# Pool-engine ordering in the attention set-up, and replication of the softmax bias rows across a head group

A Trainium2 kernel in raw Bass, reviewed for correctness before it was run.

## The reference

~~~python
import numpy as np
import jax
import jax.numpy as jnp
def _softmax(x, axis=-1):
    return jax.nn.softmax(x, axis=axis)
def _gelu(x):
    return jax.nn.gelu(x, approximate=True)
def _silu(x):
    return jax.nn.silu(x)
def _sigmoid(x):
    return jax.nn.sigmoid(x)
def _layernorm(x, axis=-1, eps=1e-05):
    m = jnp.mean(x, axis=axis, keepdims=True)
    v = jnp.var(x, axis=axis, keepdims=True)
    return (x - m) / jnp.sqrt(v + eps)
def _scatter_add(tgt, idx, src, axis=0):
    return tgt.at[idx].add(src)
def _segment_sum(src, seg, n):
    return jax.ops.segment_sum(src, seg, n)
kernel_name = 'mk_macaron_d1_jaxref_r4_919872'
def setup_inputs(seed: int=0):
    np.random.seed(seed)
    _w = jnp.asarray
    def _L0_attn_setup():
        import jax, jax.numpy as jnp
        import numpy as np
        D_MODEL = 512
        N_HEADS = 16
        D_HEAD = D_MODEL // N_HEADS
        B, S = (2, 512)
        EPS = 1e-05
        def _mhsa(X, ln_g, ln_b, Wq, bq, Wk, bk, Wv, bv, Wo, bo):
            n_ctx = X.shape[-2]
            mu = jnp.mean(X, axis=-1, keepdims=True)
            var = jnp.mean(jnp.square(X - mu), axis=-1, keepdims=True)
            Xn = (X - mu) * jax.lax.rsqrt(var + EPS) * ln_g + ln_b
            def split_heads(t):
                return t.reshape(t.shape[:-1] + (N_HEADS, D_HEAD)).swapaxes(-2, -3)
            Q = split_heads(Xn @ Wq + bq)
            K = split_heads(Xn @ Wk + bk)
            V = split_heads(Xn @ Wv + bv)
            scores = jnp.einsum('bhqd,bhkd->bhqk', Q, K) / jnp.sqrt(jnp.float32(D_HEAD))
            causal = jnp.tril(jnp.ones((n_ctx, n_ctx), dtype=bool))
            scores = jnp.where(causal, scores, jnp.float32(-jnp.inf))
            A = jax.nn.softmax(scores, axis=-1)
            AV = jnp.einsum('bhqk,bhkd->bhqd', A, V)
            AV = AV.swapaxes(-2, -3).reshape(X.shape[:-1] + (D_MODEL,))
            return AV @ Wo + bo
        key = jax.random.key(seed)
        ks = jax.random.split(key, 10)
        sd = 1.0 / np.sqrt(D_MODEL)
        inp = {'X': jax.random.normal(ks[0], (B, S, D_MODEL), dtype=jnp.float32), 'ln_g': jnp.ones((D_MODEL,), jnp.float32), 'ln_b': jnp.zeros((D_MODEL,), jnp.float32), 'Wq': jax.random.uniform(ks[1], (D_MODEL, D_MODEL), jnp.float32, -sd, sd), 'bq': jax.random.uniform(ks[2], (D_MODEL,), jnp.float32, -sd, sd), 'Wk': jax.random.uniform(ks[3], (D_MODEL, D_MODEL), jnp.float32, -sd, sd), 'bk': jax.random.uniform(ks[4], (D_MODEL,), jnp.float32, -sd, sd), 'Wv': jax.random.uniform(ks[5], (D_MODEL, D_MODEL), jnp.float32, -sd, sd), 'bv': jax.random.uniform(ks[6], (D_MODEL,), jnp.float32, -sd, sd), 'Wo': jax.random.uniform(ks[7], (D_MODEL, D_MODEL), jnp.float32, -sd, sd), 'bo': jax.random.uniform(ks[8], (D_MODEL,), jnp.float32, -sd, sd)}
        return inp
    _L0_attn_in = _L0_attn_setup()
    def _L0_ffn_setup():
        import jax, jax.numpy as jnp
        import numpy as np
        _FP4_LUT = jnp.array([0.0, 0.5, 1.0, 1.5, 2.0, 3.0, 4.0, 6.0, -0.0, -0.5, -1.0, -1.5, -2.0, -3.0, -4.0, -6.0], dtype=jnp.float32)
        GROUP_SIZE = 128
        EPS = 1e-06
        def _dequant_fp4(packed_i32, scales_f16, group_size):
            out_f, in_p = packed_i32.shape
            w = packed_i32.astype(jnp.uint32)
            shifts = jnp.arange(8, dtype=jnp.uint32) * 4
            nib = w[:, :, None] >> shifts & jnp.uint32(15)
            vals = _FP4_LUT[nib.astype(jnp.int32)].reshape(out_f, in_p * 8)
            s = scales_f16.astype(jnp.float32).T
            s_full = jnp.repeat(s, group_size, axis=1)
            return vals * s_full
        key = jax.random.key(seed)
        k1, k2, k3, k4, k5 = jax.random.split(key, 5)
        B, S, H, I = (4, 512, 512, 1408)
        x = jax.random.normal(k1, (B, S, H), dtype=jnp.float32)
        gate_up_packed = jax.random.randint(k2, (2 * I, H // 8), 0, 2147483647, dtype=jnp.int32)
        gate_up_scales = jax.random.uniform(k3, (H // GROUP_SIZE, 2 * I), dtype=jnp.float32).astype(jnp.float16)
        down_packed = jax.random.randint(k4, (H, I // 8), 0, 2147483647, dtype=jnp.int32)
        down_scales = jax.random.uniform(k5, (I // GROUP_SIZE, H), dtype=jnp.float32).astype(jnp.float16)
        return {'x': x, 'gate_up_packed': gate_up_packed, 'gate_up_scales': gate_up_scales, 'down_packed': down_packed, 'down_scales': down_scales}
    _L0_ffn_in = _L0_ffn_setup()
    _d = {'L0_attn_X': _L0_attn_in['X'], 'L0_attn_ln_g': _L0_attn_in['ln_g'], 'L0_attn_ln_b': _L0_attn_in['ln_b'], 'L0_attn_Wq': _L0_attn_in['Wq'], 'L0_attn_bq': _L0_attn_in['bq'], 'L0_attn_Wk': _L0_attn_in['Wk'], 'L0_attn_bk': _L0_attn_in['bk'], 'L0_attn_Wv': _L0_attn_in['Wv'], 'L0_attn_bv': _L0_attn_in['bv'], 'L0_attn_Wo': _L0_attn_in['Wo'], 'L0_attn_bo': _L0_attn_in['bo'], 'L0_ffn_gate_up_packed': _L0_ffn_in['gate_up_packed'], 'L0_ffn_gate_up_scales': _L0_ffn_in['gate_up_scales'], 'L0_ffn_down_packed': _L0_ffn_in['down_packed'], 'L0_ffn_down_scales': _L0_ffn_in['down_scales']}
    _x0 = _d['L0_attn_X']
    _d['L0_attn_X'] = jax.random.normal(jax.random.fold_in(jax.random.key(seed), 1), (2, 2048, 512), dtype=_x0.dtype)
    del _x0
    return _d
def reference(L0_attn_X, L0_attn_ln_g, L0_attn_ln_b, L0_attn_Wq, L0_attn_bq, L0_attn_Wk, L0_attn_bk, L0_attn_Wv, L0_attn_bv, L0_attn_Wo, L0_attn_bo, L0_ffn_gate_up_packed, L0_ffn_gate_up_scales, L0_ffn_down_packed, L0_ffn_down_scales):
    def _L0_attn_ref(X, ln_g, ln_b, Wq, bq, Wk, bk, Wv, bv, Wo, bo):
        import jax, jax.numpy as jnp
        import numpy as np
        D_MODEL = 512
        N_HEADS = 16
        D_HEAD = D_MODEL // N_HEADS
        B, S = (2, 512)
        EPS = 1e-05
        def _mhsa(X, ln_g, ln_b, Wq, bq, Wk, bk, Wv, bv, Wo, bo):
            n_ctx = X.shape[-2]
            mu = jnp.mean(X, axis=-1, keepdims=True)
            var = jnp.mean(jnp.square(X - mu), axis=-1, keepdims=True)
            Xn = (X - mu) * jax.lax.rsqrt(var + EPS) * ln_g + ln_b
            def split_heads(t):
                return t.reshape(t.shape[:-1] + (N_HEADS, D_HEAD)).swapaxes(-2, -3)
            Q = split_heads(Xn @ Wq + bq)
            K = split_heads(Xn @ Wk + bk)
            V = split_heads(Xn @ Wv + bv)
            scores = jnp.einsum('bhqd,bhkd->bhqk', Q, K) / jnp.sqrt(jnp.float32(D_HEAD))
            causal = jnp.tril(jnp.ones((n_ctx, n_ctx), dtype=bool))
            scores = jnp.where(causal, scores, jnp.float32(-jnp.inf))
            A = jax.nn.softmax(scores, axis=-1)
            AV = jnp.einsum('bhqk,bhkd->bhqd', A, V)
            AV = AV.swapaxes(-2, -3).reshape(X.shape[:-1] + (D_MODEL,))
            return AV @ Wo + bo
        return _mhsa(X, ln_g, ln_b, Wq, bq, Wk, bk, Wv, bv, Wo, bo)
    def _L0_ffn_ref(x, gate_up_packed, gate_up_scales, down_packed, down_scales):
        import jax, jax.numpy as jnp
        import numpy as np
        _FP4_LUT = jnp.array([0.0, 0.5, 1.0, 1.5, 2.0, 3.0, 4.0, 6.0, -0.0, -0.5, -1.0, -1.5, -2.0, -3.0, -4.0, -6.0], dtype=jnp.float32)
        GROUP_SIZE = 128
        EPS = 1e-06
        def _dequant_fp4(packed_i32, scales_f16, group_size):
            out_f, in_p = packed_i32.shape
            w = packed_i32.astype(jnp.uint32)
            shifts = jnp.arange(8, dtype=jnp.uint32) * 4
            nib = w[:, :, None] >> shifts & jnp.uint32(15)
            vals = _FP4_LUT[nib.astype(jnp.int32)].reshape(out_f, in_p * 8)
            s = scales_f16.astype(jnp.float32).T
            s_full = jnp.repeat(s, group_size, axis=1)
            return vals * s_full
        I = gate_up_packed.shape[0] // 2
        w_gu = _dequant_fp4(gate_up_packed, gate_up_scales, GROUP_SIZE)
        w_down = _dequant_fp4(down_packed, down_scales, GROUP_SIZE)
        gate_up = jnp.einsum('bsh,oh->bso', x, w_gu)
        gate, up = (gate_up[..., :I], gate_up[..., I:])
        h = jax.nn.silu(gate) * up
        y = jnp.einsum('bsi,hi->bsh', h, w_down)
        rms = jnp.sqrt(jnp.mean(y * y, axis=-1, keepdims=True) + EPS)
        return y / rms
    x = L0_attn_X
    x = x + 0.5 * _L0_ffn_ref(_layernorm(x, axis=-1), L0_ffn_gate_up_packed, L0_ffn_gate_up_scales, L0_ffn_down_packed, L0_ffn_down_scales)
    x = x + _L0_attn_ref(_layernorm(x, axis=-1), L0_attn_ln_g, L0_attn_ln_b, L0_attn_Wq, L0_attn_bq, L0_attn_Wk, L0_attn_bk, L0_attn_Wv, L0_attn_bv, L0_attn_Wo, L0_attn_bo)
    x = x + 0.5 * _L0_ffn_ref(_layernorm(x, axis=-1), L0_ffn_gate_up_packed, L0_ffn_gate_up_scales, L0_ffn_down_packed, L0_ffn_down_scales)
    return x
_drawn_inputs = setup_inputs
def setup_inputs(seed=0):
    import zlib
    import numpy as np
    out = dict(_drawn_inputs(seed))
    spreads = {'L0_attn_ln_g': (1.0, 0.6), 'L0_attn_ln_b': (0.0, 0.291)}
    factors = {'L0_attn_Wq': 6.877,
     'L0_attn_bq': 8.0,
     'L0_attn_Wk': 6.891,
     'L0_attn_bk': 8.0,
     'L0_attn_bv': 4.349,
     'L0_attn_bo': 2.689}
    for name, (base, spread) in spreads.items():
        noise = np.random.default_rng([zlib.crc32(name.encode()), seed]).standard_normal(out[name].shape)
        drawn = base * np.exp(spread * noise) if base else spread * noise
        out[name] = jnp.asarray(drawn.astype(out[name].dtype))
    for name, factor in factors.items():
        out[name] = (out[name] * factor).astype(out[name].dtype)
    return out
~~~

## The kernel before

This version failed with a data race:

~~~text
RaceCondition: Serialization hazard (Pool instruction with Q7 core 0 writing SBUF partitions 96-111 then Pool instruction with Q7 core 6 writing SBUF partitions 96-111): the earlier instruction is Pool instruction #116 and engine Pool is only synchronized with Pool instructions through #115 when the current instruction issues; two Q7 cores both reading, or both writing, the same 16 SBUF partitions at the same time can corrupt data and hang the Pool engine (seen on trn2 hardware). Make the Pool engine wait for the earlier instruction's completion before it issues the current one.
Earlier instruction:
I-27973 :  PL TensorScalarAffineSelect out=[dt.float16@sb86_134_set+786432:[[8192, 32], [1, 8192]]] in=[R[Pool_val_1065353216_27974], dt.float16@sb86_134_set+786432:[[8192, 32], [1, 8192]]] base=-4 pattern=[[-1, 4], [0, 2048]] channel_multiplier=1 compare_op=AluOpType.not_equal fill_value=nan  update:S[pool4]++1
Current instruction:
I-27976 :  PL Memset out=[dt.float16@sb96_144_set:[[128, 128], [1, 128]]] mode=Const constant=0  update:S[pool4]++1
~~~

~~~python
import concourse.bass as bass
import concourse.mybir as mybir
F32 = mybir.dt.float32
F32R = mybir.dt.float32r
F16 = mybir.dt.float16
BF16 = mybir.dt.bfloat16
I32 = mybir.dt.int32
U16 = mybir.dt.uint16
ALU = mybir.AluOpType
ACT = mybir.ActivationFunctionType
AX = mybir.AxisListType
B, S, D, H, DH = 2, 2048, 512, 16, 32
T = B * S
I = 1408
IC = I // 128
KC = D // 128
NT = T // 512
J = 128.0
SC = float(1.0 / (32.0 ** 0.5))
NEG = -1.0e30
BASE = 16512
class Lane:
    def __init__(self, nc, name):
        self.nc, self.name = nc, name
        self.items, self.seen = [], {}
        self.phase = 0
        self.fresh()
    def fresh(self):
        self.sem = self.nc.alloc_semaphore(f"{self.name}{self.phase}")
        self.key = f"{self.name}{self.phase}"
        self.phase += 1
        self.n = 0
    def need(self, *toks):
        for t in toks:
            if t is None:
                continue
            key, sem, value = t
            if self.seen.get(key, 0) >= value:
                continue
            self.seen[key] = value
            self.items.append(lambda e, sem=sem, value=value: e.wait_ge(sem, value))
    def do(self, fn, *toks, sig=True):
        self.need(*toks)
        if not sig:
            self.items.append(fn)
            return None
        self.n += 1
        sem = self.sem
        self.items.append(lambda e: fn(e).then_inc(sem, 1))
        return (self.key, sem, self.n)
    def last(self):
        return (self.key, self.sem, self.n) if self.n else None
    def run(self, e):
        for f in self.items:
            f(e)
class Dma:
    N = 32
    def __init__(self, nc, sp):
        self.sp = sp
        self.sems = [nc.alloc_semaphore(f"dma{i}") for i in range(self.N)]
        self.count = [0] * self.N
        self.i = 0
    def go(self, dst, src, *toks):
        k = self.i % self.N
        self.i += 1
        sem = self.sems[k]
        if self.count[k]:
            self.sp.need((f"dma{k}", sem, self.count[k]))
        self.count[k] += 16
        self.sp.need(*toks)
        self.sp.items.append(lambda e: e.dma_start(dst, src).then_inc(sem, 16))
        return (f"dma{k}", sem, self.count[k])
    def all(self):
        return [(f"dma{k}", self.sems[k], c) for k, c in enumerate(self.count) if c]
class Prog:
    def __init__(self, nc, a):
        self.nc, self.a = nc, a
        self.pe, self.dve, self.act = Lane(nc, "pe"), Lane(nc, "dve"), Lane(nc, "act")
        self.pool, self.sp = Lane(nc, "pool"), Lane(nc, "sp")
        self.lanes = [self.pe, self.dve, self.act, self.pool, self.sp]
        self.dma = Dma(nc, self.sp)
        self.nuid = 0
    def at(self, shape, dt, off):
        self.nuid += 1
        return self.nc.alloc_sbuf_tensor_at(f"sb{self.nuid}", list(shape), dt, offset=BASE + off)
    def barrier(self):
        toks = [ln.last() for ln in self.lanes] + self.dma.all()
        for ln in self.lanes:
            ln.need(*toks)
        for ln in self.lanes:
            ln.fresh()
    def mm(self, out, l, r, st, sp, *toks, sig=False):
        return self.pe.do(lambda e: e.matmul(out, l, r, start=st, stop=sp), *toks, sig=sig)
    def tr(self, out, x, ident, *toks, sig=False):
        return self.pe.do(lambda e: e.transpose(out, x, ident), *toks, sig=sig)
    def af(self, out, x, func, *toks, **kw):
        return self.act.do(lambda e: e.activation(out, x, func, **kw), *toks)
    def tt(self, ln, out, x, y, op, *toks):
        return ln.do(lambda e: e.tensor_tensor(out, x, y, op), *toks)
    def ts(self, ln, out, x, s1, s2, op0, op1, *toks):
        if op1 is None:
            return ln.do(lambda e: e.tensor_scalar(out, x, s1, None, op0), *toks)
        return ln.do(lambda e: e.tensor_scalar(out, x, s1, s2, op0, op1), *toks)
    def stt(self, out, x, s, y, op0, op1, *toks):
        return self.dve.do(lambda e: e.scalar_tensor_tensor(out, x, s, y, op0, op1), *toks)
    def cp(self, ln, out, x, *toks):
        return ln.do(lambda e: e.tensor_copy(out, x), *toks)
    def rsqrt(self, out, x, scale, eps, mult, w, *toks):
        v, g, t = w[:, 0, :], w[:, 1, :], w[:, 2, :]
        d = self.dve
        k = self.ts(d, v, x, scale, eps, ALU.mult, ALU.add, *toks)
        k = self.ts(d, t.bitcast(I32), v.bitcast(I32), 1, None, ALU.logical_shift_right, None, k)
        k = self.ts(d, g.bitcast(I32), t.bitcast(I32), -1.0, float(0x5F3759DF), ALU.mult, ALU.add, k)
        for n in range(4):
            k = self.tt(d, t, g, g, ALU.mult, k)
            k = self.tt(d, t, t, v, ALU.mult, k)
            k = self.ts(d, t, t, -0.5, 1.5, ALU.mult, ALU.add, k)
            k = self.tt(d, out if n == 3 and mult == 1.0 else g, g, t, ALU.mult, k)
        if mult != 1.0:
            k = self.ts(d, out, g, mult, None, ALU.mult, None, k)
        return k
def constants(p):
    o = 0
    def take(shape, dt, size):
        nonlocal o
        t = p.at(shape, dt, o)
        o += (size + 31) // 32 * 32
        return t
    p.idf = take([128, 128], F32, 512)
    p.idh = take([128, 128], F16, 256)
    p.idb = take([128, 128], BF16, 256)
    p.mS = take([128, 128], BF16, 256)
    p.mT = take([128, 128], BF16, 256)
    p.ones = take([128, 32], F32, 128)
    p.st = take([128, 4, 6], F32, 96)
    p.mv = take([128, 4, 2], F32, 32)
    p.rs = take([128, 4], F32, 32)
    p.w4 = take([128, 3, 4], F32, 48)
    p.ss = take([128, 4], F32, 32)
    p.r4 = take([128, 4], F32, 32)
    p.w5 = take([128, 3, 4], F32, 48)
    p.st2 = take([128, 4, 6], F32, 96)
    p.mv2 = take([128, 4, 2], F32, 32)
    p.rs2 = take([128, 4], F32, 32)
    p.bias = take([128, 4, 4], F32, 64)
    p.bvb = take([128, 512], F32, 2048)
    p.bob = take([128, 512], F32, 2048)
    p.sg = take([128, 22, 4], F32, 352)
    p.sd = take([128, 4, 11], F32, 176)
    assert o <= 8192
    a, pool = p.a, p.pool
    k0 = pool.do(lambda e: e.memset(p.idf[:, :], 0.0))
    k1 = pool.do(lambda e: e.memset(p.mS[:, :], 0.0))
    k2 = pool.do(lambda e: e.memset(p.mT[:, :], 0.0))
    pool.do(lambda e: e.memset(p.ones[:, :], 1.0))
    k0 = pool.do(lambda e: e.affine_select(out=p.idf[:, :], in_=p.idf[:, :], compare_op=ALU.not_equal, fill=1.0,
                                           base=0, pattern=[[-1, 128]], channel_multiplier=1), k0)
    pool.do(lambda e: e.affine_select(out=p.mS[:, :], in_=p.mS[:, :], compare_op=ALU.is_ge, fill=NEG,
                                      base=0, pattern=[[-1, 128]], channel_multiplier=1), k1)
    pool.do(lambda e: e.affine_select(out=p.mT[:, :], in_=p.mT[:, :], compare_op=ALU.is_ge, fill=NEG,
                                      base=0, pattern=[[1, 128]], channel_multiplier=-1), k2)
    p.cp(pool, p.idh[:, :], p.idf[:, :], k0)
    p.cp(pool, p.idb[:, :], p.idf[:, :], k0)
    rows = p.at([16, 128], F32, 143360)
    ks = [p.dma.go(rows[4 * n:4 * n + 4, :], a[f"L0_attn_{name}"].rearrange("(c p) -> c p", p=128))
          for n, name in enumerate(("ln_g", "ln_b", "bq", "bk"))]
    k = p.tr(p.b[7][:, 0:16], rows[:, :], p.idf[0:16, 0:16], k0, *ks, sig=True)
    k = p.cp(p.dve, p.bias[:, :, :].rearrange("p a b -> p (a b)"), p.b[7][:, 0:16], k)
    p.ts(p.dve, p.bias[:, 2, :], p.bias[:, 2, :], SC, None, ALU.mult, None, k)
    p.barrier()
    p.dma.go(p.bvb[:, :], a["L0_attn_bv"].partition_broadcast(128))
    p.dma.go(p.bob[:, :], a["L0_attn_bo"].partition_broadcast(128))
def psum(p):
    p.bank = [p.nc.alloc_psum_tensor(f"ps{i}", [128, 512], F32) for i in range(2)]
    p.pair = [p.nc.alloc_psum_tensor(f"pp{i}", [128, 2, 512], F32) for i in range(3)]
    p.b = [p.bank[0][:, :], p.bank[1][:, :]] + [p.pair[i][:, n, :] for i in range(3) for n in range(2)]
def ffn_memory(p):
    o = 8192
    p.wga, p.wgb = p.at([128, KC, 2 * I], F32R, o), p.at([128, KC, 2 * I], F32R, o + 45056)
    p.wda, p.wdb = p.at([128, IC, D], F32R, o + 90112), p.at([128, IC, D], F32R, o + 112640)
    o = 143360
    p.x1 = [p.at([128, KC, 512], F32R, o + 8192 * i) for i in range(2)]
    p.x2 = [p.at([128, KC, 512], F32R, o + 16384 + 8192 * i) for i in range(2)]
    o = 176128
    p.h1 = [p.at([128, 512], F32R, o + 2048 * i) for i in range(3)]
    p.h2 = [p.at([128, 512], F32R, o + 6144 + 2048 * i) for i in range(3)]
    p.sil = [p.at([128, 512], F32, o + 12288 + 2048 * i) for i in range(2)]
    p.h = [p.at([128, 512], F32, o + 16384 + 2048 * i) for i in range(2)]
    o = 196608
    p.xb = [p.at([128, 512], F32, o + 2048 * i) for i in range(4)]
    p.xr = [p.at([128, 512], F32, o + 8192 + 2048 * i) for i in range(3)]
    p.junk = p.at([128, 512], BF16, o + 14336)
def dequant(p):
    o = 143360
    pk = p.at([128, 22, 64], I32, o)
    pd = p.at([128, 4, 176], I32, o + 5632)
    v16 = p.at([128, 2816, 4], U16, o + 8448)
    v16d = p.at([128, 1408, 4], U16, o + 30976)
    t1 = [p.at([128, 1408], U16, o + 42240 + 2816 * i) for i in range(2)]
    w32 = [p.at([128, 4, 128], F32, o + 47872 + 2048 * i) for i in range(3)]
    w32d = [p.at([128, 11, 128], F32, o + 54016 + 5632 * i) for i in range(2)]
    sc16 = p.at([11, 2816 + 512], F16, 98304 + 13312)
    sc32 = p.at([11, 2816 + 512], F32, 98304)
    a, dve = p.a, p.dve
    kpk = p.dma.go(pk[:, :, :], a["L0_ffn_gate_up_packed"].rearrange("(t p) w -> p t w", p=128))
    ks1 = p.dma.go(sc16[0:4, 0:2816], a["L0_ffn_gate_up_scales"])
    ks2 = p.dma.go(sc16[0:11, 2816:3328], a["L0_ffn_down_scales"])
    kpd = p.dma.go(pd[:, :, :], a["L0_ffn_down_packed"].rearrange("(t p) w -> p t w", p=128))
    c1 = p.af(sc32[0:4, 0:2816], sc16[0:4, 0:2816], ACT.Copy, ks1, scale=16384.0)
    c2 = p.af(sc32[0:11, 2816:3328], sc16[0:11, 2816:3328], ACT.Copy, ks2, scale=16384.0)
    p.pe.need(p.pool.last())
    for t in range(22):
        k1 = p.tr(p.b[0][:, 4 * t:4 * t + 4], sc32[0:4, 128 * t:128 * t + 128], p.idf[0:4, 0:4], c1, sig=t == 21)
    for t in range(4):
        k2 = p.tr(p.b[1][:, 11 * t:11 * t + 11], sc32[0:11, 2816 + 128 * t:2944 + 128 * t], p.idf[0:11, 0:11], c2,
                  sig=t == 3)
    e1 = p.af(p.sg[:, :, :].rearrange("p a b -> p (a b)"), p.b[0][:, 0:88], ACT.Copy, k1)
    e2 = p.af(p.sd[:, :, :].rearrange("p a b -> p (a b)"), p.b[1][:, 0:44], ACT.Copy, k2)
    tfree = [None, None]
    def decode(src, dst, n0, n1, *toks):
        u = src[:, n0:n1]
        pend = []
        last = []
        for i in range(5):
            if i < 4:
                t = t1[i % 2][:, 0:n1 - n0]
                ka = p.ts(dve, t, u, 12 - 4 * i, 0x8000, ALU.logical_shift_left, ALU.bitwise_and, tfree[i % 2], *toks)
                sh = 9 - 4 * i
                op = ALU.logical_shift_left if sh >= 0 else ALU.logical_shift_right
                kb = p.ts(dve, dst[:, n0:n1, i], u, abs(sh), 0x0E00, op, ALU.bitwise_and)
                pend.append((i, t, kb))
            if i >= 1:
                m, t, kb = pend.pop(0)
                tfree[m % 2] = p.tt(dve, dst[:, n0:n1, m], dst[:, n0:n1, m], t, ALU.bitwise_or, kb)
                last.append(tfree[m % 2])
        return last[-1]
    ug = pk[:, :, :].rearrange("p a b -> p (a b)").bitcast(U16)
    ud = pd[:, :, :].rearrange("p a b -> p (a b)").bitcast(U16)
    vg = v16[:, :, :].rearrange("p a b -> p (a b)").bitcast(F16)
    vd = v16d[:, :, :].rearrange("p a b -> p (a b)").bitcast(F16)
    free = [e1, e2, None, None]
    wfree = [None] * 3
    n = 0
    def split(bank, outa, outb, k):
        ka = p.af(outa, bank, ACT.Copy, k)
        return p.stt(outb, outa, -127.0 / 128.0, bank, ALU.mult, ALU.add, ka)
    for half in range(2):
        kd = decode(ug, v16, 1408 * half, 1408 * half + 1408, kpk)
        for t in range(11 * half, 11 * half + 11):
            w = w32[t % 3]
            kw = p.tt(dve, w[:, :, :], vg[:, 512 * t:512 * t + 512].rearrange("p (g i) -> p g i", g=4),
                      p.sg[:, t, :].unsqueeze(2).broadcast_to([128, 4, 128]), ALU.mult, kd, e1, wfree[t % 3])
            bk = p.b[n % 4]
            for g in range(4):
                k = p.tr(bk[:, 128 * g:128 * g + 128], w[:, g, :], p.idf[:, :], kw, free[n % 4], sig=g == 3)
            wfree[t % 3] = k
            free[n % 4] = split(bk.rearrange("p (g i) -> p g i", g=4), p.wga[:, :, 128 * t:128 * t + 128],
                                p.wgb[:, :, 128 * t:128 * t + 128], k)
            n += 1
    kd = decode(ud, v16d, 0, 1408, kpd)
    wfree = [None] * 2
    for t in range(4):
        w = w32d[t % 2]
        kw = p.tt(dve, w[:, :, :], vd[:, 1408 * t:1408 * t + 1408].rearrange("p (g i) -> p g i", g=11),
                  p.sd[:, t, :].unsqueeze(2).broadcast_to([128, 11, 128]), ALU.mult, kd, e2, wfree[t % 2])
        for g0 in range(0, 11, 4):
            m = min(4, 11 - g0)
            bk = p.b[n % 4]
            for g in range(m):
                k = p.tr(bk[:, 128 * g:128 * g + 128], w[:, g0 + g, :], p.idf[:, :], kw, free[n % 4], sig=g == m - 1)
            free[n % 4] = split(bk[:, 0:128 * m].rearrange("p (g i) -> p g i", g=m),
                                p.wda[:, g0:g0 + m, 128 * t:128 * t + 128], p.wdb[:, g0:g0 + m, 128 * t:128 * t + 128], k)
            n += 1
        wfree[t % 2] = k
def spill_views(p):
    out = []
    for w, d, n in ((p.wga, p.dga, 11264), (p.wgb, p.dgb, 11264), (p.wda, p.dda, 5632), (p.wdb, p.ddb, 5632)):
        v = w[:, :, :].rearrange("p a b -> p (a b)").bitcast(F32)
        out.append([(v[:, n // 8 * i:n // 8 * (i + 1)], d[:, n // 8 * i:n // 8 * (i + 1)]) for i in range(8)])
    return out
def ffn(p, src, dst, spill):
    pe, dve, act, pool = p.pe, p.dve, p.act, p.pool
    TB = p.b[0]
    ring = [p.b[1], p.b[2], p.b[3]]
    Y = p.b[4:8]
    srcv = src.rearrange("(n t p) d -> n t p d", t=4, p=128)
    dstv = dst.rearrange("(n t p) d -> n t p d", t=4, p=128)
    tb_free = [None]
    xb_free = [None] * 4
    mv_free = [None]
    x_free = [None, None]
    x_ready = {}
    def stats(tt):
        ks = []
        for tb in range(4):
            kl = p.dma.go(p.xb[tb][:, :], srcv[tt, tb], xb_free[tb])
            o, x = p.st[:, tb, :], p.xb[tb][:, :]
            k = dve.do(lambda e, o=o, x=x: e.bn_stats(o, x), kl)
            m = p.mv[:, tb, :]
            k = dve.do(lambda e, o=o, m=m: e.bn_aggr(m, o), k, mv_free[0])
            ks.append(k)
        k = p.rsqrt(p.rs[:, :], p.mv[:, :, 1], 1.0, 1e-5, 128.0, p.w4, *ks)
        out = []
        for tb in range(4):
            out.append(p.ts(pool, p.xb[tb][:, :], p.xb[tb][:, :], p.mv[:, tb, 0:1], p.rs[:, tb:tb + 1],
                            ALU.subtract, ALU.mult, k))
        mv_free[0] = out[3]
        return out
    def chunk(tt, c, kn):
        for tb in range(4):
            k = p.tr(TB[:, 128 * tb:128 * tb + 128], p.xb[tb][:, 128 * c:128 * c + 128], p.idf[:, :], kn[tb],
                     tb_free[0], sig=tb == 3)
            if c == 3:
                xb_free[tb] = k
        if c == 3:
            for tb in range(4):
                xb_free[tb] = k
        i = tt % 2
        ka = p.af(p.x1[i][:, c, :], TB, ACT.Copy, k, x_free[i], scale=(1.0 - 1.0 / J) / J)
        kb = p.stt(p.x2[i][:, c, :], p.x1[i][:, c, :], -J, TB, ALU.mult, ALU.add, ka)
        tb_free[0] = kb
        x_ready[tt] = kb
    ring_free = [None] * 3
    nring = [0]
    sil_free, h_free = [None] * 2, [None] * 2
    hh_free = [None] * 3
    h_ready = {}
    y_free = [None] * 4
    def proj(tt, col):
        r = nring[0] % 3
        nring[0] += 1
        i = tt % 2
        for c in range(KC):
            p.mm(ring[r], p.wga[:, c, col:col + 128], p.x1[i][:, c, :], c == 0, False, ring_free[r], x_ready[tt])
            k = p.mm(ring[r], p.wgb[:, c, col:col + 128], p.x2[i][:, c, :], False, c == KC - 1, sig=c == KC - 1)
        return r, k
    def up(tt, i):
        u = tt * IC + i
        rg, kg = proj(tt, 128 * i)
        s, h = p.sil[u % 2], p.h[u % 2]
        h1, h2 = p.h1[u % 3], p.h2[u % 3]
        ks = p.af(s[:, :], ring[rg], ACT.Silu, kg, sil_free[u % 2])
        ring_free[rg] = ks
        ru, ku = proj(tt, I + 128 * i)
        if i == IC - 1:
            x_free[tt % 2] = ku
        kh = p.stt(h[:, :], s[:, :], J, ring[ru], ALU.mult, ALU.mult, ks, ku, h_free[u % 2])
        ring_free[ru] = kh
        sil_free[u % 2] = kh
        k1 = p.af(h1[:, :], h[:, :], ACT.Copy, kh, hh_free[u % 3], scale=(1.0 - 1.0 / J) / J)
        k2 = p.stt(h2[:, :], h1[:, :], -J, h[:, :], ALU.mult, ALU.add, k1)
        h_free[u % 2] = k2
        h_ready[u] = k2
    def down(tt, i):
        u = tt * IC + i
        h1, h2 = p.h1[u % 3], p.h2[u % 3]
        for tb in range(4):
            c = slice(128 * tb, 128 * tb + 128)
            p.mm(Y[tb], h1[:, c], p.wda[:, i, :], i == 0, False, h_ready[u], y_free[tb])
            k = p.mm(Y[tb], h2[:, c], p.wdb[:, i, :], False, i == IC - 1, sig=i == IC - 1 or tb == 3)
            if i == IC - 1:
                ky[tb] = k
        hh_free[u % 3] = k
    ky = [None] * 4
    xr_free = [None] * 3
    nxr = [0]
    r4_free = [None]
    def finish(tt):
        kl, slot = [], []
        ks = []
        for tb in range(4):
            o = p.ss[:, tb:tb + 1]
            ks.append(p.af(p.junk[:, :], Y[tb], ACT.Square, ky[tb], r4_free[0], act.last(), accum_out=o))
        k = p.rsqrt(p.r4[:, :], p.ss[:, :], 1.0 / D, 1e-6, 0.5, p.w5, *ks)
        for tb in range(4):
            s = nxr[0] % 3
            nxr[0] += 1
            kx = p.dma.go(p.xr[s][:, :], srcv[tt, tb], xr_free[s])
            ko = p.stt(p.xr[s][:, :], Y[tb], p.r4[:, tb:tb + 1], p.xr[s][:, :], ALU.mult, ALU.add, kx, k)
            y_free[tb] = ko
            xr_free[s] = p.dma.go(dstv[tt, tb], p.xr[s][:, :], ko)
        r4_free[0] = ko
    kn = stats(0)
    for c in range(KC):
        chunk(0, c, kn)
    units = [(tt, i) for tt in range(NT) for i in range(IC)]
    for tt, i in units:
        if i == 1 and tt + 1 < NT:
            kn = stats(tt + 1)
        up(tt, i)
        if i in (3, 5, 7, 9) and tt + 1 < NT:
            chunk(tt + 1, (i - 3) // 2, kn)
        if i == 0 and tt:
            down(tt - 1, IC - 1)
            finish(tt - 1)
        elif i == 2:
            down(tt, 0)
            down(tt, 1)
        elif i > 2:
            down(tt, i - 1)
        if spill is not None and i == 5:
            for w in spill:
                s, d = w[tt]
                p.dma.go(d, s)
    down(NT - 1, IC - 1)
    finish(NT - 1)
def qkv(p, b):
    pe, dve, act, pool = p.pe, p.dve, p.act, p.pool
    a = p.a
    o = 106496
    wh = [p.at([128, KC, D], F32R, o + 16384 * i) for i in range(3)]
    wl = [p.at([128, KC, D], F32R, o + 16384 * i + 8192) for i in range(3)]
    o += 49152
    xb = [p.at([128, 512], F32, o + 2048 * i) for i in range(4)]
    xnt = [p.at([128, 512], F32, o + 8192 + 2048 * i) for i in range(2)]
    q32 = [p.at([128, 512], F32, o + 12288 + 2048 * i) for i in range(2)]
    o += 16384
    xh = [p.at([128, KC, 512], F32R, o + 16384 * i) for i in range(2)]
    xl = [p.at([128, KC, 512], F32R, o + 16384 * i + 8192) for i in range(2)]
    wraw = [p.at([128, KC, D], F32, o + 16384 + 8192 * i) for i in range(2)]
    wfree = [None, None]
    kw = []
    for n, name in enumerate(("Wq", "Wk", "Wv")):
        w = wraw[n % 2]
        k = p.dma.go(w[:, :, :], a[f"L0_attn_{name}"].rearrange("(c p) n -> p c n", p=128), wfree[n % 2])
        k = p.cp(dve, wh[n][:, :, :], w[:, :, :], k)
        k = p.tt(dve, wl[n][:, :, :], w[:, :, :], wh[n][:, :, :], ALU.subtract, k)
        wfree[n % 2] = k
        kw.append(k)
    srcv = p.xa[S * b:S * (b + 1), :].rearrange("(n t p) d -> n t p d", t=4, p=128)
    tbank = [p.b[0], p.b[1]]
    t_free = [None, None]
    ring = p.b[2:8]
    ring_free = [None] * 6
    nr = [0]
    xb_free = [None] * 4
    xnt_free, q32_free, x_free = [None] * 2, [None] * 2, [wfree[0], wfree[1]]
    x_free = [None, kw[2]]
    s_free = [None, None]
    x_ready = {}
    nx, nq = [0], [0]
    def norm(tt):
        for rnd in range(2):
            st, mv, rs = (p.st, p.mv, p.rs) if rnd == 0 else (p.st2, p.mv2, p.rs2)
            ks = []
            for tb in range(4):
                if rnd == 0:
                    kl = p.dma.go(xb[tb][:, :], srcv[tt, tb], xb_free[tb])
                else:
                    kl = kn[tb]
                o_, x_, m_ = st[:, tb, :], xb[tb][:, :], mv[:, tb, :]
                k = dve.do(lambda e, o=o_, x=x_: e.bn_stats(o, x), kl)
                ks.append(dve.do(lambda e, o=o_, m=m_: e.bn_aggr(m, o), k, s_free[rnd]))
            k = p.rsqrt(rs[:, :], mv[:, :, 1], 1.0, 1e-5, 1.0, p.w4 if rnd == 0 else p.w5, *ks)
            kn = []
            for tb in range(4):
                kn.append(p.ts(pool, xb[tb][:, :], xb[tb][:, :], mv[:, tb, 0:1], rs[:, tb:tb + 1],
                               ALU.subtract, ALU.mult, k))
            s_free[rnd] = kn[3]
        i = tt % 2
        for c in range(KC):
            f = c % 2
            for tb in range(4):
                k = p.tr(tbank[f][:, 128 * tb:128 * tb + 128], xb[tb][:, 128 * c:128 * c + 128], p.idf[:, :], kn[tb],
                         t_free[f], sig=tb == 3)
            s = nx[0] % 2
            nx[0] += 1
            ka = p.af(xnt[s][:, :], tbank[f], ACT.Identity, k, xnt_free[s], scale=p.bias[:, 0, c:c + 1],
                      bias=p.bias[:, 1, c:c + 1])
            t_free[f] = ka
            kh = p.cp(dve, xh[i][:, c, :], xnt[s][:, :], ka, x_free[i])
            kl = p.tt(dve, xl[i][:, c, :], xnt[s][:, :], xh[i][:, c, :], ALU.subtract, kh)
            xnt_free[s] = kl
        for tb in range(4):
            xb_free[tb] = k
        x_ready[tt] = kl
    def group(tt, lh, ll, rh, rl, kw):
        r = nr[0] % 6
        nr[0] += 1
        for c in range(KC):
            p.mm(ring[r], lh(c), rh(c), c == 0, False, ring_free[r], x_ready[tt], kw)
            p.mm(ring[r], lh(c), rl(c), False, False)
            k = p.mm(ring[r], ll(c), rh(c), False, c == KC - 1, sig=c == KC - 1)
        return r, k
    def proj(tt):
        i = tt % 2
        ts_ = slice(512 * tt, 512 * tt + 512)
        for f in range(4):
            fs = slice(128 * f, 128 * f + 128)
            for n, dst in ((0, p.qs), (1, p.ks)):
                r, k = group(tt, lambda c: wh[n][:, c, fs], lambda c: wl[n][:, c, fs], lambda c: xh[i][:, c, :],
                             lambda c: xl[i][:, c, :], kw[n])
                s = nq[0] % 2
                nq[0] += 1
                ka = p.af(q32[s][:, :], ring[r], ACT.Identity, k, q32_free[s], scale=SC if n == 0 else 1.0,
                          bias=p.bias[:, 2 + n, f:f + 1])
                ring_free[r] = ka
                kh = p.cp(dve, dst[:, f, 0, ts_], q32[s][:, :], ka)
                q32_free[s] = p.tt(pool, dst[:, f, 1, ts_], q32[s][:, :], dst[:, f, 0, ts_], ALU.subtract, kh)
        for tb in range(4):
            c0 = slice(128 * tb, 128 * tb + 128)
            r, k = group(tt, lambda c: xh[i][:, c, c0], lambda c: xl[i][:, c, c0], lambda c: wh[2][:, c, :],
                         lambda c: wl[2][:, c, :], kw[2])
            ring_free[r] = p.tt(dve, p.v[:, 4 * tt + tb, :], ring[r], p.bvb[:, :], ALU.add, k)
        x_free[i] = k
    norm(0)
    for tt in range(4):
        if tt < 3:
            norm(tt + 1)
        proj(tt)
def attention(p, b):
    pe, dve, act, pool = p.pe, p.dve, p.act, p.pool
    o = 106496
    kp = [p.at([128, 4, S], F16, o + 16384 * i) for i in range(2)]
    qp = [p.at([128, 4, S], F16, o + 32768 + 16384 * i) for i in range(2)]
    o += 65536
    E = [p.at([128, 4, 512], F32, o + 8192 * i) for i in range(2)]
    o += 16384
    rec = p.at([128, 512], F32, o)
    pm = [p.at([128, 16, 4], F32, o + 2048 + 256 * i) for i in range(2)]
    nm = [p.at([128, 4, 4], F32, o + 2560 + 64 * i) for i in range(2)]
    mc = [p.at([128, 4, 32], F16, o + 2688 + 256 * i) for i in range(2)]
    mbank = [p.b[0], p.b[1]]
    st = [p.pair[0], p.pair[1]]
    AV, RS = p.b[6], p.b[7]
    avn = p.qs[:, :, :, :].rearrange("p g a s -> p g (a s)").bitcast(F32)
    kc = []
    for i in range(2):
        k = pool.do(lambda e, x=kp[i]: e.memset(x[96:128, :, :], 0.0))
        for s in range(2):
            k = pool.do(lambda e, x=kp[i], s=s: e.affine_select(
                out=x[96:128, :, :], in_=x[96:128, :, :], compare_op=ALU.not_equal, fill=1.0, base=-4 * s,
                pattern=[[-1, 4], [0, S]], channel_multiplier=1), k)
        kc.append(k)
    km = [pool.do(lambda e, x=mc[i]: e.memset(x[:, :, :], 0.0)) for i in range(2)]
    mc_free = [km[0], km[1]]
    last_use = {}
    stacked = {}
    def restack(hg):
        i = hg % 2
        ks = []
        for j in range(4):
            rows = slice(32 * j, 32 * j + 32)
            for r, w in ((0, 0), (1, 1), (2, 0)):
                ks.append(p.dma.go(kp[i][32 * r:32 * r + 32, j, :], p.ks[rows, hg, w, :], last_use.get(hg - 2)))
            for r, w in ((0, 0), (1, 0), (2, 1)):
                ks.append(p.dma.go(qp[i][32 * r:32 * r + 32, j, :], p.qs[rows, hg, w, :], last_use.get(hg - 2)))
        stacked[hg] = ks
    m_free = [None, None]
    nmx = [0]
    pm_free, nm_free = [None, None], [None, None]
    ngrp = [0]
    biased = {}
    def max_units():
        pend = None
        for hg in range(4):
            i = hg % 2
            for qt in range(4):
                g = ngrp[0] % 2
                ngrp[0] += 1
                cnt = 0
                for qb in range(4):
                    q0 = 512 * qt + 128 * qb
                    nk = q0 + 128
                    for j in range(4):
                        for ck in range(qt + 1):
                            k0, k1 = 512 * ck, min(512 * ck + 512, nk)
                            r = nmx[0] % 2
                            nmx[0] += 1
                            diag = k1 == nk
                            if stacked.get(hg) is None:
                                raise ValueError("not stacked")
                            k = p.mm(mbank[r][:, 0:k1 - k0], qp[i][0:96, j, q0:q0 + 128], kp[i][0:96, j, k0:k1], True,
                                     not diag, m_free[r], *stacked[hg], sig=not diag)
                            if diag:
                                k = p.mm(mbank[r][:, k1 - k0 - 128:k1 - k0], p.idb[:, :], p.mS[:, :], False, True, sig=True)
                            out, x = pm[g][:, 4 * qb + j, ck:ck + 1], mbank[r][:, 0:k1 - k0]
                            m_free[r] = dve.do(lambda e, out=out, x=x: e.reduce_max(out, x, AX.X), k, pm_free[g])
                            cnt += 1
                            if pend is not None and cnt == 3:
                                pend()
                                pend = None
                            yield (hg, qt)
                pend = combine(hg, qt, g, m_free)
        pend()
        yield (3, 3)
    def combine(hg, qt, g, m_free):
        out, x = nm[g][:, :, :].rearrange("p a b -> p (a b)"), pm[g][:, :, 0:qt + 1]
        k = dve.do(lambda e: e.reduce_max(out, x, AX.X, negate=True), dve.last(), nm_free[g])
        pm_free[g] = k
        k = p.cp(dve, mc[g][:, :, 0:4], nm[g][:, :, :], k, mc_free[g])
        kd = p.tt(dve, mc[g][:, :, 4:8], nm[g][:, :, :], mc[g][:, :, 0:4], ALU.subtract, k)
        nm_free[g] = kd
        def rows():
            r = nmx[0] % 2
            nmx[0] += 1
            for qb in range(4):
                k = p.mm(mbank[r][96:128, 128 * qb:128 * qb + 128], mc[g][:, qb, :], p.idh[:, :], True, True, kd,
                         m_free[r], sig=qb == 3)
            mc_free[g] = k
            q = slice(512 * qt, 512 * qt + 512)
            i = hg % 2
            k = p.af(qp[i][96:128, 0, q], mbank[r][96:128, :], ACT.Copy, k, last_use.get(hg - 2))
            m_free[r] = k
            for j in range(1, 4):
                k2 = p.cp(pool, qp[i][96:128, j, q], qp[i][96:128, 0, q], k)
            biased[(hg, qt)] = (k, k2)
        return rows
    gen = max_units()
    state = {"done": (0, -1)}
    def advance(n):
        for _ in range(n):
            try:
                state["done"] = next(gen)
            except StopIteration:
                return
    def until(hg, qt):
        while (hg, qt) not in biased:
            next(gen)
    steps = [(hg, qt, kt) for hg in range(4) for qt in range(4) for kt in range(4 * qt + 4)]
    st_free = [None, None]
    e_free = [None, None]
    exp_ready = {}
    av_free = [None]
    def score(n, h):
        hg, qt, kt = steps[n]
        i = hg % 2
        off = max(0, kt - 4 * qt) * 128
        for jj in range(2):
            j = 2 * h + jj
            diag = kt >= 4 * qt
            k = p.mm(st[h][:, jj, off:512], kp[i][:, j, 128 * kt:128 * kt + 128],
                     qp[i][:, j, 512 * qt + off:512 * qt + 512], True, not diag, st_free[h], kc[i], *biased[(hg, qt)],
                     sig=jj == 1 and not diag)
            if diag:
                k = p.mm(st[h][:, jj, off:off + 128], p.idb[:, :], p.mT[:, :], False, True, sig=jj == 1)
        st_free[h] = p.af(E[n % 2][:, 2 * h:2 * h + 2, off:512], st[h][:, :, off:512], ACT.Exp, k, e_free[n % 2])
        exp_ready[(n, h)] = st_free[h]
        last_use[hg] = k
    def weigh(n):
        hg, qt, kt = steps[n]
        off = max(0, kt - 4 * qt) * 128
        first, last = kt == 0, kt == 4 * qt + 3
        for j in range(4):
            h = 4 * hg + j
            p.mm(AV[32 * j:32 * j + 32, off:512], p.v[:, kt, 32 * h:32 * h + 32], E[n % 2][:, j, off:512], first, last,
                 exp_ready[(n, j // 2)], av_free[0])
        for j in range(4):
            k = p.mm(RS[32 * j:32 * j + 32, off:512], p.ones[:, :], E[n % 2][:, j, off:512], first, last, sig=j == 3)
        e_free[n % 2] = k
        if last:
            k = dve.do(lambda e: e.reciprocal(rec[:, :], RS), k, av_free[0])
            av_free[0] = p.tt(dve, avn[:, hg, 512 * qt:512 * qt + 512], AV, rec[:, :], ALU.mult, k)
    restack(0)
    restack(1)
    p.pe.need(*kc)
    advance(24)
    nstack = 2
    for n, (hg, qt, kt) in enumerate(steps):
        if kt == 0:
            until(hg, qt)
        rate = 5 if n % 40 < 24 and hg == 0 else 4
        score(n, 0)
        if qt == 3 and kt == 15 and hg + 2 < 4:
            pass
        advance(rate // 2)
        score(n, 1)
        if n:
            weigh(n - 1)
        if kt == 15 and hg + 2 < 4:
            restack(hg + 2)
        advance(rate - rate // 2)
    weigh(len(steps) - 1)
def outproj(p, b):
    pe, dve, act, pool = p.pe, p.dve, p.act, p.pool
    o = 106496
    wh, wl = p.at([128, KC, D], F32R, o), p.at([128, KC, D], F32R, o + 8192)
    wraw = p.at([128, KC, D], F32, o + 16384)
    o += 24576
    ah = [p.at([128, KC, 512], F32R, o + 16384 * i) for i in range(2)]
    al = [p.at([128, KC, 512], F32R, o + 16384 * i + 8192) for i in range(2)]
    o += 32768
    xr = [p.at([128, 512], F32, o + 2048 * i) for i in range(4)]
    avn = p.qs[:, :, :, :].rearrange("p g a s -> p g (a s)").bitcast(F32)
    k = p.dma.go(wraw[:, :, :], p.a["L0_attn_Wo"].rearrange("(c p) n -> p c n", p=128))
    k = p.cp(dve, wh[:, :, :], wraw[:, :, :], k)
    kw = p.tt(dve, wl[:, :, :], wraw[:, :, :], wh[:, :, :], ALU.subtract, k)
    src = p.xa[S * b:S * (b + 1), :].rearrange("(n t p) d -> n t p d", t=4, p=128)
    dst = p.xc[S * b:S * (b + 1), :].rearrange("(n t p) d -> n t p d", t=4, p=128)
    a_free, ring_free, xr_free = [None] * 2, [None] * 8, [None] * 4
    n = 0
    for q in range(4):
        i = q % 2
        x = avn[:, :, 512 * q:512 * q + 512]
        k = p.cp(dve, ah[i][:, :, :], x, a_free[i])
        ka = p.tt(dve, al[i][:, :, :], x, ah[i][:, :, :], ALU.subtract, k)
        for tb in range(4):
            r, s = n % 8, n % 4
            n += 1
            c0 = slice(128 * tb, 128 * tb + 128)
            kx = p.dma.go(xr[s][:, :], src[q, tb], xr_free[s])
            kx = p.tt(pool, xr[s][:, :], xr[s][:, :], p.bob[:, :], ALU.add, kx)
            for c in range(KC):
                p.mm(p.b[r], ah[i][:, c, c0], wh[:, c, :], c == 0, False, ring_free[r], ka, kw)
                p.mm(p.b[r], ah[i][:, c, c0], wl[:, c, :], False, False)
                k = p.mm(p.b[r], al[i][:, c, c0], wh[:, c, :], False, c == KC - 1, sig=c == KC - 1)
            ring_free[r] = p.tt(dve, xr[s][:, :], p.b[r], xr[s][:, :], ALU.add, k, kx)
            xr_free[s] = p.dma.go(dst[q, tb], xr[s][:, :], ring_free[r])
        a_free[i] = k
def program(nc, a):
    p = Prog(nc, a)
    p.xa = nc.dram_tensor("xa", [T, D], F32).ap()
    p.xc = nc.dram_tensor("xc", [T, D], F32).ap()
    p.dga, p.dgb = (nc.dram_tensor(n, [128, 11264], F32).ap() for n in ("dga", "dgb"))
    p.dda, p.ddb = (nc.dram_tensor(n, [128, 5632], F32).ap() for n in ("dda", "ddb"))
    psum(p)
    constants(p)
    ffn_memory(p)
    dequant(p)
    p.barrier()
    ffn(p, a["L0_attn_X"].rearrange("b s d -> (b s) d"), p.xa, spill_views(p))
    p.barrier()
    p.qs = p.at([128, 4, 2, S], F16, 8192)
    p.ks = p.at([128, 4, 2, S], F16, 40960)
    p.v = p.at([128, 16, D], F32, 73728)
    for b in range(B):
        qkv(p, b)
        p.barrier()
        attention(p, b)
        p.barrier()
        outproj(p, b)
        p.barrier()
    for w in spill_views(p):
        for s, d in w:
            p.dma.go(s, d)
    p.barrier()
    ffn(p, p.xc, a["out"].rearrange("b s d -> (b s) d"), None)
    p.barrier()
    with nc.Block() as block:
        @block.sync
        def _(e):
            p.sp.run(e)
        @block.tensor
        def _(e):
            p.pe.run(e)
        @block.vector
        def _(e):
            p.dve.run(e)
        @block.scalar
        def _(e):
            p.act.run(e)
        @block.gpsimd
        def _(e):
            p.pool.run(e)
_INS = ["L0_attn_X", "L0_attn_ln_g", "L0_attn_ln_b", "L0_attn_Wq", "L0_attn_bq", "L0_attn_Wk", "L0_attn_bk",
        "L0_attn_Wv", "L0_attn_bv", "L0_attn_Wo", "L0_attn_bo", "L0_ffn_gate_up_packed", "L0_ffn_gate_up_scales",
        "L0_ffn_down_packed", "L0_ffn_down_scales"]
def kernel(**inputs):
    import numpy as np
    import concourse.bacc as bacc
    from concourse.bass_utils import run_bass_kernel_spmd
    nc = bacc.Bacc("TRN2", target_bir_lowering=False, num_devices=1)
    arrays, a = {}, {}
    for name in _INS:
        x = np.ascontiguousarray(inputs[name])
        arrays[name] = x
        a[name] = nc.dram_tensor(name, x.shape, mybir.dt.from_np(x.dtype), kind="ExternalInput").ap()
    a["out"] = nc.dram_tensor("out", (B, S, D), F32, kind="ExternalOutput").ap()
    program(nc, a)
    r = run_bass_kernel_spmd(nc, [arrays], core_ids=[0])
    return r.results[0]["out"]
~~~

## The change

The change orders the Pool instructions of the attention phase whose partition ranges map onto different Q7 cores. The `mc` memsets, which span all 128 partitions, wait for the last selector write on partitions 96–127, and Pool waits for those memsets before it goes on. The bias rows of head 0 are then copied to heads 1–3 by one Pool copy with a broadcast source, replacing three separate copies.

~~~diff
--- before.py
+++ after.py
@@ -531,9 +531,10 @@
             k = pool.do(lambda e, x=kp[i], s=s: e.affine_select(
                 out=x[96:128, :, :], in_=x[96:128, :, :], compare_op=ALU.not_equal, fill=1.0, base=-4 * s,
                 pattern=[[-1, 4], [0, S]], channel_multiplier=1), k)
         kc.append(k)
-    km = [pool.do(lambda e, x=mc[i]: e.memset(x[:, :, :], 0.0)) for i in range(2)]
+    km = [pool.do(lambda e, x=mc[i]: e.memset(x[:, :, :], 0.0), kc[1]) for i in range(2)]
+    pool.need(km[1])
     mc_free = [km[0], km[1]]
     last_use = {}
     stacked = {}
     def restack(hg):
@@ -601,10 +602,9 @@
             q = slice(512 * qt, 512 * qt + 512)
             i = hg % 2
             k = p.af(qp[i][96:128, 0, q], mbank[r][96:128, :], ACT.Copy, k, last_use.get(hg - 2))
             m_free[r] = k
-            for j in range(1, 4):
-                k2 = p.cp(pool, qp[i][96:128, j, q], qp[i][96:128, 0, q], k)
+            k2 = p.cp(pool, qp[i][96:128, 1:4, q], qp[i][96:128, 0:1, q].broadcast_to([32, 3, 512]), k)
             biased[(hg, qt)] = (k, k2)
         return rows
     gen = max_units()
     state = {"done": (0, -1)}
~~~

## The check

The check is the build for the chip, then a run in the instruction-level simulator with its race detector on. The run must end, and the outputs must be finite and agree with the reference within bounds. The ways it can end:

A. it passes
B. a data race: two accesses to the same memory (SBUF, PSUM or DRAM) that nothing orders, a PSUM bank conflict among them
C. a semaphore race: a wait that different increments can meet, or an increment or clear that is not ordered with a wait and can change what the wait sees
D. deadlock or hang: instructions wait on each other for ever, whether the build finds the cycle, the simulator stops, or the run times out
E. NaN or inf turns up in an output or on the way
F. wrong values: finite, but they differ from the reference by more than the check allows
G. a read of memory that was never written or still holds another tile's data, or an access out of bounds
H. the build refuses the kernel: no space, an operand or instruction that the hardware rules do not allow, or a check of the builder such as low-precision accumulation
I. the chip stops the program with an error

## The review, before the run

**Pool against Pool.** The tool message shows that an instruction starting at partition 96 runs on cores 0 and 1, while a 128-partition one reaches the same rows from cores 6 and 7. Each switch of range therefore needs a completion wait. The Trainium skill's GPSIMD Engine Reference agrees that consecutive Pool instructions are no barrier between cores.
- qkv (128 rows) to `memset(x[96:128])`: `barrier()` makes Pool wait on its own `last()`.
- Selector memsets and `affine_select`s: all on 96:128, so the same cores, and each select waits on `k`.
- Selectors to `mc[0]`: the memset now waits for `kc[1]`, the sixth Pool token of the phase, so all six are complete. `mc[1]` has the same range as `mc[0]`.
- `mc` to the first bias copy: `pool.need(km[1])` waits for value 8.
- Later Pool work in attention is only the 96:128 copy. The exit barrier then covers outproj's 128-row adds.

**The merged copy.** The source `[96:128, 0:1, q]` becomes [32,3,512] with a zero middle step. The destination is heads 1–3, so the two do not overlap. `broadcast_to` is already used in `dequant`. `k2` is defined and goes into `biased`, which every `score` matmul waits on.

**Bias rows over trips.** ACT writes `qp[i][96:128, 0, q]` after `last_use.get(hg - 2)`. That token is final by then, because `stacked[2]` and `stacked[3]` appear only after the last step of group 0 and 1. The Pool copy waits on that ACT token, so it also follows the old score reads.

**`kp`/`qp` restack.** The DMAs for `hg+2` wait for the last score of `hg`. The max matmuls of `hg` come earlier on PE. Rows 0–95 (DMA) and 96–127 (Pool, ACT) are disjoint.

**`avn` over `p.qs`.** Normalised output for `hg` overwrites only `qs[:, hg]`. PE waited on all 24 restack DMAs of `hg` before the chain that leads to that DVE write.

**PSUM.**
- `mbank` alternates under `m_free`, which holds a DVE token, or an ACT token after `rows`.
- `st[h]` is held by `st_free`.
- AV and RS are held by `av_free`; RS follows AV in PE order.
- `E[n%2]` waits on `e_free` from `weigh(n-2)`, which precedes `score(n)`.
- The four AV groups sit in separate 32-partition quadrants, and the skill's PSUM page gives zero regions per bank and quadrant. At `kt == 0`, `off` is 0, so `start` covers all 512 columns.

**`pm`, `nm`, `mc`.** For one `g`, the next use waits on `pm_free`, `nm_free` and `mc_free`. `rows` sets `mc_free` after three units of the following group, before `combine` runs again for that `g`. Columns 8:32 of `mc` stay zero.

**Waits and deadlock.** Tokens come only from instructions already listed, so list order is a feasible schedule. A DMA semaphore is reused only after SP waits for its previous count.

**Values.**
- Rows 0–95 give hi·hi, hi·lo and lo·hi in fp16. The selector adds the hi and lo parts of −max at rows j and j+4.
- `mS` keeps k≤q with q on partitions; `mT` keeps the same with k on partitions.
- The diagonal element always remains, so RS is near 1 or larger.
- The FFN's two-product split leaves about −128·d·e, where d and e are the rounding errors of the two operands, which is small.
- Features land as 128·hg + 32j + d, matching the `Wo` chunks.

**After attention.** outproj's `xr` and banks are guarded by `xr_free` and `ring_free`. The weight restore copies the spilled bytes back between barriers, and the second FFN reuses code already simulated.

**Least trust.** The attention inner loop had not run when the earlier version stopped. Diagonal groups put `stop` on a 128-column subset, and AV's last matmul covers only 384:512. The skill's PSUM page says the last-matmul flag has no hardware effect, so this should be harmless. A stricter group check or an untested numeric bound is the remaining exposure.

Chances: A 0.71, B 0.08, C 0.02, D 0.03, E 0.02, F 0.08, G 0.02, H 0.03, I 0.01.

Forecast: A

## The result

The version passed the check.

## Why

The earlier run decides where to look. It stopped on a Pool hazard: a `TensorScalarAffineSelect` on partitions 96 and up, then a `Memset` over 128 partitions. The message names Q7 core 0 for the first and core 6 for the second, both writing partitions 96–111. `base=-4` makes the first a select with `s=1`. Counting allocations in `attention`, `sb86` and `sb96` are ten apart, which fits `kp[1]` and `mc[0]`. So the pair is the select that sets `kc[1]` and the first `mc` memset.

**Selectors to `mc`.** The memset now carries `kc[1]`. The Pool lane is fresh after the barrier, so the `kp[0]` instructions raise it to 3 and those for `kp[1]` to 6. Waiting for 6 means all six are complete. `kc[0]`, value 3, would not have covered the reported select (not run). The second memset needs no further wait, because it has the same 128-partition range as the first.

**`mc` to the bias copies.** The next Pool work returns to rows 96–127, the same change of range in reverse. `pool.need(km[1])` waits for 8, so both memsets are done. The data chain alone would not cover this. The first `rows()` depends on `mc[0]` through `mc_free[g]`. It is issued at the third unit of the second group, before `combine` first touches `mc[1]`. Without the line, nothing would order the `mc[1]` memset before the first copy (not run).

**No self-deadlock.** Both new waits ask for values that earlier Pool items in list order produce.

**Bias rows.** `k2` comes from one copy that writes heads `1:4` from head `0:1`, so source and destination do not overlap. Every head gets all eight rows. The ones in `kp` at rows j and j+4 pick that head's high and low part. `score` waits on `*biased[(hg, qt)]`, that is, on both the ACT write and the Pool copy. Waiting on `k` alone would let PE read heads 1–3 too early (not run).

**Zero padding.** `mc[g][:, qb, :]` is read whole, 32 columns, while DVE writes only 0:8. The memsets, with `mc_free = [km[0], km[1]]`, keep columns 8:32 at zero. `mc` lies over bytes that `xh[1]` held in `qkv`, so without the memsets those columns would hold leftover bits read as fp16, and a zero in `kp` would not cancel a NaN or inf among them (not run).

**Running ahead.** Maxima take 160 units per head group. After the first 40 steps `advance` has requested 24 + 24·5 + 16·4 = 208, after the next 40, 368. `until` pulls 19 more during the first 40 steps, so the units issued are 227 and 387. Group 2 starts after unit 320 and group 3 after 480. So `restack(2)` and `restack(3)` come in time, and `last_use.get(hg - 2)` is final when it is read.

**Softmax.** The shift is the same for every key of a query, so its rounding cancels when AV is divided by RS.

The evidence does not separate the three edits. The merged copy looks unnecessary for ordering, since the three old copies shared one partition range, but that form was not run with the two waits in place. The margin by which the outputs agree is also not shown.

## On a chip

The tool message says this hazard was seen on trn2 hardware, where it can corrupt data and hang the Pool engine. On this hazard the pass shows only that the race detector found none left under its model of which Q7 core serves which partitions. How the chip rounds the `F32R` splits in the projections and the FFN, and so the margin there, rests on nothing shown.

## The review in hindsight

The forecast was right. The step that decided it was the walk over every change of Pool partition range: qkv to the selectors, selectors to `mc`, `mc` to the bias copies, and out to outproj, each closed by a named wait or a barrier.

Two statements go slightly too far. The review says the message shows "cores 0 and 1" and "cores 6 and 7"; it prints only core 0 and core 6, and the other two are inferred. The FFN remainder is given as "−128·d·e". With both errors taken as stored minus exact, the algebra gives plus 128·d·e; the size, which is what mattered, is right.

The review closes `pool.need(km[1])` by counting alone. It does not say why the line is needed although the copies already wait on ACT: for the first copy that chain reaches `mc[0]` only. The doubt it kept about `stop` on a column subset in the diagonal groups was reasonable, since the earlier run stopped before that loop. The pass removes it for the simulator.

## What to carry to other kernels

The race report here named one pair only, so look for the return switch before running again. Check that a wait's value covers the last instruction of the earlier range, and do not count on a data dependency that reaches only one of two buffers.
